# A change to a kernel

A Trainium2 kernel in raw Bass. Each change is traced through the code before it is run; then its result is given, and at the end why.

## The inputs

From the reference program:

~~~python
kernel_name = 'mk_gnn_preln_d4_gnn_r32_9aa2c1'
~~~

The reference program's inputs, by name, type and shape:

~~~text
x: float32 [3125, 256]
src: int32 [50000]
dst: int32 [50000]
edge_attr_5: float32 [50000, 5]
edge_weight: float32 [50000]
L0_gnn_edge_rep: float32 [6250, 256]
L0_gnn_W1: float32 [512, 256]
L0_gnn_g1: float32 [256]
L0_gnn_b1: float32 [256]
L0_gnn_W2a: float32 [256, 512]
L0_gnn_g2a: float32 [512]
L0_gnn_b2a: float32 [512]
L0_gnn_W2b: float32 [512, 256]
L0_gnn_g2b: float32 [256]
L0_gnn_b2b: float32 [256]
L0_gnn_epsilon: float32 []
L1_gnn_lin0_w: float32 [256, 256]
L1_gnn_lin0_b: float32 [256]
L1_gnn_conv_w: float32 [3, 256, 256]
L2_gnn_weight: float32 [256, 256]
L2_gnn_attn_l: float32 [4, 64]
L2_gnn_attn_r: float32 [4, 64]
L3_gnn_W1: float32 [256, 256]
L3_gnn_b1: float32 [256]
L3_gnn_W2: float32 [256, 256]
L3_gnn_b2: float32 [256]
L3_gnn_wa1: float32 [256]
L3_gnn_ba1: float32 [1]
L3_gnn_wa2: float32 [256]
L3_gnn_ba2: float32 [1]
~~~

## The kernel

This version passes the check below. Parts that the changes do not touch are left out, as marked.

~~~python
from contextlib import ExitStack
import concourse.bass as bass
from concourse import mybir
ALU = mybir.AluOpType
ACT = mybir.ActivationFunctionType
F32 = mybir.dt.float32
F32R = mybir.dt.float32r
BF16 = mybir.dt.bfloat16
F16 = mybir.dt.float16
U8 = mybir.dt.uint8
I32 = mybir.dt.int32
AX_X = mybir.AxisListType.X
P = 128
N = 3125
E = 50000
H = 256
NT = -(-N // P)
NP = NT * P
LAST = N - (NT - 1) * P
BLK = 448
NB = -(-N // BLK)
LD = NB * BLK
JH = H // P
NG = 7
# ... lines 25 to 36 left out
SPARE = NP * LD
TINY = 1e-20
HEADS = 4
OC = H // HEADS
XW = H + 2 * HEADS
XE = H + HEADS
GROUPS = ((0, 4), (4, 3))
GROUPS_0 = ((0, 3), (3, 3), (6, 1))
UW = 2 * BLK
# ... lines 46 to 54 left out
LG = 5
AHEAD = 1
DRAIN_AT = 3
NSPLIT = NT // LG
# ... lines 59 to 72 left out
W3 = ((0, P), (P, P), (2 * P, P), (3 * P, BLK - 3 * P))
# ... lines 74 to 95 left out
UNITS = [(pi, *u) for pi in range(5) for u in units_of(pi)]
FIRST = [min(q for q, u in enumerate(UNITS) if u[0] == pi) for pi in range(5)] + [len(UNITS)]
def unit_keys(q):
    pi, gi, _, blocks = UNITS[q]
    return [(groups_of(pi)[gi][0], j, b) for j in range(JH) for b in blocks]
def group_keys(pi, gi):
    return [k for q in range(FIRST[pi], FIRST[pi + 1]) if UNITS[q][1] == gi and UNITS[q][2] == NT - 1 for k in unit_keys(q)]
def group_start(pi, gi):
    return min(q for q in range(FIRST[pi], FIRST[pi + 1]) if UNITS[q][1] == gi)
def psum_plan():
    tg = [(j, g) for g in range(-(-NT // 4)) for j in range(JH)]
    pairs = [(g,) for g in range(-(-NT // 2))]
    dense = [[key for gi in range(len(groups_of(pi))) for key in group_keys(pi, gi)] for pi in range(5)]
    plan = []
    def add(stage, keys, who):
        plan.extend((stage, k, who) for k in keys)
    add("ix", [(0,), (1,), (2,)], "V")
    add("base", [(0,)], "V")
    add("erT", tg, "A")
    add("Q", pairs, "A")
    add("hT", tg, "A")
    add("P", pairs, "A")
    add("mean", [(0,), (1,)], "V")
    add("turn", [(0,)], "A")
    for q in range(FIRST[1]):
        if q + 1 < FIRST[1]:
            add("turn", [(q + 1,)], "A")
        if UNITS[q][2] == NT - 1:
            add("agg0", unit_keys(q), "V")
    add("h2", [(j, b) for j in range(2 * JH) for b in range(NB)], "A")
    add("h3", [(j, b) for j in range(JH) for b in range(NB)], "A")
    add("back0", pairs, "V")
    add("gT1", tg, "A")
    add("x0", [(j, b) for j in range(JH) for b in range(NB)], "A")
    add("x0n", pairs, "V")
    add("dinv", [(g,) for g in range(-(-NT // 4))], "V")
# ... lines 132 to 142 stand in the diff
    add("a1", [(b,) for b in range(NB)], "A")
    add("agg3", dense[4], "V")
    add("back3", pairs, "V")
    return plan
def gnn_kernel(nc, x, src, dst, edge_weight, edge_rep, W1, g1, b1, W2a, g2a, b2a, W2b, g2b, b2b,
               epsilon, lin0_w, lin0_b, conv_w, gat_w, attn_l, attn_r, aW1, ab1, aW2, ab2,
               wa1, ba1, wa2, ba2, out):
    plan = psum_plan()
    number = {(s, k): g for g, (s, k, _) in enumerate(plan)}
    nth, seen = [], {"A": 0, "V": 0}
    for _, _, who in plan:
        seen[who] += 1
        nth.append(seen[who])
# ... lines 156 to 168 left out
    with ExitStack() as ctx:
# ... lines 170 to 174 left out
        pairs = nc.dram_tensor("pairs", (SPARE + NG * P, 2), F32).ap()
# ... lines 176 to 180 left out
        tab_x = nc.dram_tensor("tab_x", (NP, XE), F32).ap()
        tab_l = nc.dram_tensor("tab_l", (NP, HEADS), F32).ap()
        pairs_rows = pairs[0:SPARE].rearrange("(r c) o -> r (c o)", c=LD)
# ... lines 184 to 200 left out
        RA, RB, RC, RD, RE, RF = (k * W_ for k in range(6))
        x_nat = view(RA, NT, H)
        g_nat = view(RB, NT, H)
        gT = view(RC, JH, NP)
# ... lines 205 to 208 left out
        zeros = ring_t[:, 0:BLK]
        R_AT = BLK
# ... lines 211 to 213 left out
        assert PAY2 + 16 * NT <= RING * UW and NCH <= 16 * NT <= BLK
# ... lines 215 to 234 left out
        hot_s = [typed(f"hot_s{k}", reg_at + 4 * at + 2 * k * BLK, KS, BF16) for k in range(8)]; at += 4 * BLK
# ... lines 236 to 262 left out
        DR = (NB - 1) * BLK
# ... lines 264 to 267 left out
        gT2 = view(RF, JH, NP)
        xt_nat, xt_edge = view(RD, NT, XW), view(RD + NT * XW, NT, XE)
        mix = view(RD, NT, H)
        xiT, xj_nat, a1row = view(RD, JH, NP), view(RE, NT, H), view(RF, LD)
# ... lines 272 to 278 left out
        wts = sb("wts", [P, 8 * H + 2 * XW + 6 * H + 6 * H])
# ... lines 280 to 284 left out
        gatw = weight(10 * H, JH, XW)
# ... lines 286 to 311 left out
        prior = sb("prior", [P, P])
# ... lines 313 to 330 left out
        epsc = sb("epsc", [P, 4])
        i_src, i_dst = base_i, tot[:, :].bitcast(I32)
        el = sb("el", [P, NT, HEADS])
        al = sb("al", [P, NT, HEADS])
# ... lines 335 to 348 left out
        filled, drained_v, drained_a = names("filled", "drained_v", "drained_a")
        drained = {"V": drained_v, "A": drained_a}
        ln_var, ln_std, ln_scale, ln_out = names("ln_var", "ln_std", "ln_scale", "ln_out")
# ... lines 352 to 379 left out
        gat_w_ready, xt_stored, gi_ready, gat_loaded, l_stored, x_plus = names(
            "gat_w_ready", "xt_stored", "gi_ready", "gat_loaded", "l_stored", "x_plus")
        edge_l = [sem(f"edge_l{s}") for s in range(NSPLIT)]
        edge_x = [sem(f"edge_x{s}") for s in range(NSPLIT)]
# ... lines 384 to 397 left out
        def empty_bank(eng, g, also=()):
            eng.wait_ge(filled, g + 1)
            return ps[bank_of[g]]
        def tiles_of(key, per):
            return range(key[-1] * per, min(NT, key[-1] * per + per))
# ... lines 403 to 407 left out
        def wait_unit_used(eng, q):
            pi, _, t, _ = UNITS[q]
            if t == NT - 1:
                eng.wait_ge(filled, number[PASSES[pi], unit_keys(q)[-1]] + 1)
# ... lines 412 to 443 left out
        def high_rows(q):
# ... lines 445 to 447 left out
            if pi == 4:
                nc.scalar.wait_ge(att_mul, q - FIRST[4] + 1)
# ... lines 450 to 454 left out
            if pi == 0:
                nc.scalar.activation(high, counted(q)[:, :, 0], ACT.Copy).then_inc(rows_high, 1)
            elif pi == 4:
                nc.scalar.activation(high, att[(q - FIRST[4]) % ROWS][:, 0:w], ACT.Copy).then_inc(rows_high, 1)
            else:
                nc.scalar.activation(high, slot[:, 0:w], ACT.Identity,
                                     scale=dinv[:, t:t + 1]).then_inc(rows_high, 1)
        def low_rows(q):
            pi, _, t, _ = UNITS[q]
# ... lines 464 to 468 left out
            elif pi == 4:
                nc.vector.tensor_tensor(low, att[(q - FIRST[4]) % ROWS][:, 0:w], high, ALU.subtract).then_inc(rows_low, 1)
# ... lines 471 to 473 left out
        def low_pass(pi, skip, drain, beside=lambda u: None):
            groups = range(1, len(groups_of(pi)))
            drains = {group_start(pi, gi) + DRAIN_AT: gi - 1 for gi in groups}
            for q in range(FIRST[pi] + skip, FIRST[pi + 1]):
# ... lines 478 to 480 left out
                beside(q - FIRST[pi])
# ... lines 482 to 484 left out
        def _(sp):
# ... lines 486 to 494 left out
            sp.dma_start(epsc[:, 0:1], epsilon.unsqueeze(0).to_broadcast([P, 1])).then_inc(g_loaded, 16)
# ... lines 496 to 498 left out
            wide = zeros.unsqueeze(1).to_broadcast([P, 2 * NB, BLK])
            for t in range(NT):
                sp.dma_start(pairs_rows[t * P:(t + 1) * P].rearrange("r (a b) -> r a b", a=2 * NB), wide).then_inc(zeroed, 16)
            sp.dma_start(pairs[SPARE:SPARE + NG * P].rearrange("(p a) o -> p (a o)", p=P), zeros[:, 0:2 * NG]).then_inc(zeroed, 16)
            sp.dma_start(weights_rows[LD:NP].rearrange("r (a b) -> r a b", a=NB), wide[0:NP - LD, 0:NB, :]).then_inc(zeroed, 16)
# ... lines 504 to 540 left out
            def load_unit(q):
                pi, _, t, blocks = UNITS[q]
                slot, full, _ = ring_slot(q)
                n, c0 = unit_width(q), blocks[0] * BLK
                if pi == 4:
                    if q < FIRST[4] + RING // 2:
                        wait_unit_used(sp, FIRST[4] - 1)
                    else:
                        sp.wait_ge(att_mul, q - FIRST[4] - RING // 2 + 1)
# ... lines 550 to 555 left out
            def store_turned(q):
                _, _, t, (b,) = UNITS[q]
# ... lines 558 to 561 left out
                sp.wait_ge(drained_a, nth[number["turn", (q,)]])
                sp.dma_start(weights_rows[b * BLK:b * BLK + 3 * P, c0:c0 + n].rearrange("(i p) c -> p i c", p=P),
                             turned[k][:, 0:3, 0:n]).then_inc(turn_stored[k], 16)
                sp.dma_start(weights_rows[b * BLK + 3 * P:(b + 1) * BLK, c0:c0 + n],
                             turned[k][0:BLK - 3 * P, 3, 0:n]).then_inc(turn_stored[k], 16)
            def stream(pi):
# ... lines 568 to 572 left out
                for q in range(FIRST[pi] + (RING if pi == 0 else 0), FIRST[pi + 1]):
# ... lines 574 to 576 left out
                if pi == 0:
                    for q in range(FIRST[1] - RING - TURN_LAG, FIRST[1]):
# ... lines 579 to 587 left out
            sp.dma_start(lin0, lin0_w.rearrange("(j p) n -> p j n", p=P)).then_inc(w_loaded, 16)
            sp.dma_start(gatw[:, :, 0:H], gat_w.rearrange("(j p) n -> p j n", p=P)).then_inc(w_loaded, 16)
            sp.dma_start(w31, aW1.rearrange("(j p) n -> p j n", p=P)).then_inc(w_loaded, 16)
            sp.dma_start(w32, aW2.rearrange("(j p) n -> p j n", p=P)).then_inc(w_loaded, 16)
            for (name, n), v in zip(VECS, (g2a, b2a, g2b, b2b, lin0_b, ab1, wa1)):
                o = V0[name]
                sp.dma_start(vec[:, o:o + n], v.rearrange("(j p) -> p j", p=P)).then_inc(w_loaded, 16)
            sp.dma_start(epsc[:, 1:2], ba1.unsqueeze(0).to_broadcast([P, 1])).then_inc(w_loaded, 16)
# ... lines 596 to 605 stand in the diff
            sp.dma_start(ab2row, ab2.unsqueeze(0).to_broadcast([P, H])).then_inc(gat_loaded, 16)
            sp.dma_start(wa2row, wa2.unsqueeze(0).to_broadcast([P, H])).then_inc(gat_loaded, 16)
            stream(4)
            for k, t0 in enumerate(range(0, NT - 1, OUTT)):
                sp.wait_ge(drained_v, nth[number["back3", ((t0 + OUTT - 1) // 2,)]])
                sp.dma_start(out[t0 * P:(t0 + OUTT) * P].rearrange("(t p) c -> p t c", p=P),
                             x_nat[:, t0:t0 + OUTT, :]).then_inc(stored, 16)
            sp.wait_ge(drained_v, nth[number["back3", (NPAIR - 1,)]])
# ... lines 614 to 617 left out
        def _(pool):
# ... lines 619 to 632 left out
            def add_cell(k):
# ... lines 634 to 637 left out
                pool.indirect_dma_start(pairs, bass.IndirectOffsetOnAxis(ap=ix_c[:, k:k + 1], axis=0),
                                        vals[:, k, :], None, compute_op=ALU.add).then_inc(cell_added, 16)
            def gather(k):
# ... lines 641 to 643 left out
                pool.indirect_dma_start(gp[:, k % 8, :], None, tab_p,
                                        bass.IndirectOffsetOnAxis(ap=s_ix[:, k:k + 1], axis=0)).then_inc(gathered[k % 8], 16)
# ... lines 646 to 657 left out
            for k in range(done, NE):
                add_cell(k)
            pool.memset(i_src[:, :], N).then_inc(gi_cleared, 1)
            pool.memset(i_dst[:, :], N).then_inc(gi_cleared, 1)
            pool.wait_ge(gi_cleared, 2)
            full = (NT - 1) * P
            for ix, dram in ((i_src, src), (i_dst, dst)):
                pool.dma_start(ix[:, 0:NT - 1], dram[0:full].rearrange("(t p) -> p t", p=P)).then_inc(gi_ready, 16)
# ... lines 666 to 680 stand in the diff
        def _(act):
            act_step = Signal(ctx.enter_context(nc.semaphore("act_step")))
            def emptied(ins):
                ins.then_inc(drained_a, 1)
            def layernorm(k, before=lambda q: None, stage=None, dest=None):
                def apply(q):
                    act.wait_ge(ln_scale, k * (NT // LG) + q + 1)
                    for t in range(q * LG, (q + 1) * LG):
                        act.activation(g_nat[:, t, :], x_nat[:, t, :], ACT.Relu, bias=sc[:, 3, t:t + 1],
                                       scale=sc[:, 2, t:t + 1]).then_inc(ln_out, 1)
                    if stage:
                        copy_groups(q * LG // 4)
                copied = [0]
                def copy_groups(upto):
                    for g in range(copied[0], upto):
                        ts = tiles_of((g,), 4)
# ... lines 697 to 704 stand in the diff
                for q in range(NT // LG):
                    before(q)
                    act.wait_ge(ln_var, k * (NT // LG) + q + 1)
                    ts = slice(q * LG, (q + 1) * LG)
                    act.activation(sc[:, 1, ts], sc[:, 0, ts], ACT.Sqrt).then_inc(ln_std, 1)
                    if q:
                        apply(q - 1)
                apply(NT // LG - 1)
# ... lines 713 to 723 stand in the diff
                    bank = empty_bank(act, q)
                    ts = tiles_of((g,), 2)
                    emptied(act.activation(dest[:, ts[0]:ts[-1] + 1, :],
                                           bank[:, 0:len(ts) * H].rearrange("p (t c) -> p t c", c=H), ACT.Copy))
            def load_rows(dst_t, dram, s):
                act.dma_start(dst_t[:, 0:NT - 1, :], nat(dram)).then_inc(s, 16)
                act.dma_start(dst_t[0:48, NT - 1, :], dram[(NT - 1) * P:(NT - 1) * P + 48]).then_inc(s, 16)
                act.dma_start(dst_t[48:LAST, NT - 1, :], dram[(NT - 1) * P + 48:N]).then_inc(s, 16)
# ... lines 732 to 743 left out
            for g in range(-(-NT // 4)):
                ts = tiles_of((g,), 4)
                for j in range(JH):
                    bank = empty_bank(act, number["erT", (j, g)])
                    emptied(act.activation(erT[:, j, ts[0] * P:(ts[-1] + 1) * P], bank[:, 0:len(ts) * P], ACT.Copy))
            load_cells(1)
            copy_pairs("Q", q_nat)
            layernorm(0, stage="hT", dest=gT)
            load_cells(2)
            copy_pairs("P", g_nat)
# ... lines 754 to 756 left out
            act.dma_start(nat(tab_p), g_nat[:, 0:NT - 1, :]).then_inc(tables_stored, 16)
            act.dma_start(tab_p[(NT - 1) * P:(NT - 1) * P + 48], g_nat[0:48, NT - 1, :]).then_inc(tables_stored, 16)
            act.dma_start(tab_p[(NT - 1) * P + 48:N], g_nat[48:LAST, NT - 1, :]).then_inc(tables_stored, 16)
            load_cells(4)
            for i in range(NBAT):
                act.wait_ge(unit_ready, i + 1)
                for c in range(8 * i, 8 * i + 8):
                    wait(act, sorted_n, c - 7)
                    h, u = hot_l[c % 8], unit_hot[i % 2][:, c % 8 * P:(c % 8 + 1) * P]
                    act.activation(h[:, 0:P], u, ACT.Copy, scale=pay1[:, c:c + 1])
                    act.activation(h[:, P:2 * P], u, ACT.Copy, scale=pay2[:, c:c + 1]).then_inc(lanes_ready, 1)
                if i % 3 == 0:
                    load_cells(EARLY + i // 3 + 2)
                if i == 30:
                    act.wait_ge(centred, 2)
                    act.wait_ge(tables_stored, 16 * 4)
                    act.activation(lhs_r[RB][:, :], q_nat, ACT.Copy).then_inc(q_high_ready, 1)
            for i in range(NPASS):
                for q in range(4 * i, 4 * i + 4):
                    act.wait_ge(z_ready, q + 1)
                    act.activation(zsq[q % SQ], zz[q % ZS], ACT.Square).then_inc(sq_ready, 1)
                    for c in (2 * q, 2 * q + 1) if i < NBAT else ():
                        act.activation(dist[c % 2], cols[:, :], ACT.Abs, bias=t_nlo[:, c:c + 1]).then_inc(dist_ready, 1)
                        act.wait_ge(dist_ready, c + 1)
                        wait(act, deg_done, c - 3)
                        act.activation(low[c % 4], dist[c % 2], ACT.Relu, bias=1.0, scale=-1.0).then_inc(low_ready, 1)
# ... lines 783 to 787 left out
            act.activation(gT[:, :, :], gT[:, :, :], ACT.Identity, scale=epsc[:, 3:4]).then_inc(gT_scaled, 1)
            def high_lhs(pi, s, dest, got):
                act.wait_ge(lhs_in, lhs_step(pi, s))
                act.activation(dest, got, ACT.Copy).then_inc(lhs_high, 1)
            def high_step(pi, s):
                ts = slice(s * LG, (s + 1) * LG)
                got = en if pi == 0 else view(lhs_at[pi][1], NT, H)
                high_lhs(pi, s, lhs_split(pi, 0)[:, ts, :], got[:, ts, :])
            def high_pass(pi, skip):
                for q in range(FIRST[pi] + skip, FIRST[pi + 1]):
                    high_rows(q)
            def turn_out(q):
                t, k = UNITS[q][2], turn_slot(q)
                if t % 2 == 0:
                    wait(act, turn_stored[k], 32 * (pair_no[q] // TURN))
                bank = empty_bank(act, number["turn", (q,)])
                n = min(P, LD - t * P)
                emptied(act.activation(turned[k][:, :, t % 2 * P:t % 2 * P + n],
                                       bank.rearrange("p (i c) -> p i c", i=4)[:, :, 0:n], ACT.Copy))
            for q in range(FIRST[1]):
                if q % ROWS == 0 and q // ROWS < NSPLIT:
# ... lines 809 to 812 left out
            for q in range(FIRST[1] - TURN_LEAD, FIRST[1]):
                turn_out(q)
            for stage, dest, nj in (("h2", h2T, 2 * JH), ("h3", h3T, JH)):
                if stage == "h3":
                    act.wait_ge(filled, number["h2", (2 * JH - 1, NB - 1)] + 1)
                for j in range(nj):
                    for b in range(NB):
                        bank = empty_bank(act, number[stage, (j, b)])
                        emptied(act.activation(dest[:, j, b * BLK:(b + 1) * BLK], bank[:, 0:BLK], ACT.Copy))
                    r = j if stage == "h2" else 2 * JH + j
# ... lines 823 to 825 left out
                    for b in range(NB):
                        act.activation(dest[:, j, b * BLK:(b + 1) * BLK], dest[:, j, b * BLK:(b + 1) * BLK], ACT.Relu,
                                       bias=sc[:, 3, j:j + 1], scale=sc[:, 2, j:j + 1]).then_inc(bnn_relu, 1)
            layernorm(1, stage="gT1", dest=gT)
            act.wait_ge(w_loaded, 16 * LOADS)
            act.wait_ge(bnn_relu, 3 * JH * NB)
            act.wait_ge(filled, number["h3", (JH - 1, NB - 1)] + 1)
            for j in range(JH):
                for b in range(NB):
                    bank = empty_bank(act, number["x0", (j, b)])
                    emptied(act.activation(x0T[:, j, b * BLK:(b + 1) * BLK], bank[:, 0:BLK], ACT.Relu,
                                           bias=vec[:, V0["lin0_b"] + j:V0["lin0_b"] + j + 1]))
            for q in range(FIRST[1], FIRST[1] + ROWS):
                high_rows(q)
            for li in range(3):
                for gi in range(NPAIR) if li else ():
                    ts = slice(2 * gi, min(NT, 2 * gi + 2))
                    high_lhs(1 + li, gi, lhs_split(1, 0)[:, ts, :], out_pair[gi % 2][:, 0:ts.stop - ts.start, :])
                high_pass(1 + li, ROWS)
                if li < 2:
                    for q in range(FIRST[2 + li], FIRST[2 + li] + ROWS):
                        high_rows(q)
            layernorm(2, stage="gT2", dest=gT2)
            def exponentials(q):
# ... lines 850 to 856 stand in the diff
            for j in range(JH):
                for b in range(NB):
# ... lines 859 to 869 stand in the diff
                    wait_unit_used(act, FIRST[4] + u - ROWS)
                if gi == 0 and blocks[0] == 0 and t % LG == 0:
                    act.wait_ge(xj_ready, t // LG + 1)
# ... lines 873 to 880 stand in the diff
                high_rows(q)
        @block.tensor
        def _(pe):
            def open_bank(g):
                if prev_of[g] is not None:
                    pe.wait_ge(drained[plan[prev_of[g]][2]], nth[prev_of[g]])
                return ps[bank_of[g]]
            def to_T(stage, src_nat, done, base, behind=None):
                for gi in range(-(-NT // 4)):
                    for j in range(JH):
                        bank = open_bank(number[stage, (j, gi)])
                        ts = tiles_of((gi,), 4)
                        for t in ts:
                            if done is not None:
                                pe.wait_ge(done, base + t + 1)
                            m = pe.transpose(bank[:, (t - ts[0]) * P:(t - ts[0] + 1) * P],
                                             src_nat[:, t, j * P:(j + 1) * P], ident[:, :])
                        m.then_inc(filled, 1)
                    if behind and gi:
                        behind(gi - 1)
                if behind:
                    behind(gi)
            def node_rows(stage, lhs, rhs, width=H, per=2, nk=JH, base=0, block_ready=None):
                for gi in range(-(-NT // per)):
                    bank = open_bank(number[stage, (gi,)])
                    ts = tiles_of((gi,), per)
                    if block_ready:
                        wait_block(block_ready, min(NB - 1, ((ts[-1] + 1) * P - 1) // BLK))
                    for t in ts:
                        for k in range(nk):
                            m = pe.matmul(bank[:, (t - ts[0]) * width:(t - ts[0] + 1) * width],
                                          lhs[:, k, t * P:(t + 1) * P], rhs[:, base + k, :],
                                          start=(k == 0), stop=(k == nk - 1))
                    m.then_inc(filled, 1)
            def wait_block(name, b):
                for b0, nb in groups_of(PASSES.index(name)):
                    if b0 <= b < b0 + nb:
                        pe.wait_ge(drained_v, nth[number[name, (b0, JH - 1, b)]])
            def node_cols(stage, w, rhs, nj, nk, relu_ready=None, block_ready=None):
                for j in range(nj):
                    for b in range(NB):
                        bank = open_bank(number[stage, (j, b)])
# ... lines 923 to 926 left out
                        for k in range(nk):
                            m = pe.matmul(bank[:, 0:BLK], w[:, k, j * P:(j + 1) * P], rhs[:, k, b * BLK:(b + 1) * BLK],
                                          start=(k == 0), stop=(k == nk - 1))
                        m.then_inc(filled, 1)
            def back(stage, src_T, block_ready=None, tail=None, relu_ready=None):
                for gi in range(-(-NT // 2)):
                    bank = open_bank(number[stage, (gi,)])
                    ts = tiles_of((gi,), 2)
                    if block_ready:
                        wait_block(block_ready, min(NB - 1, ((ts[-1] + 1) * P - 1) // BLK))
                    if relu_ready is not None:
                        pe.wait_ge(bnn_relu, relu_ready + min(NB, -(-(ts[-1] + 1) * P // BLK)))
# ... lines 939 to 944 left out
                    m.then_inc(filled, 1)
            def turn(q):
                _, full, n = ring_slot(q)
                pe.wait_ge(full, n)
                bank = open_bank(number["turn", (q,)])
                for i, (o, w) in enumerate(W3):
                    m = pe.transpose(bank[0:w, i * P:(i + 1) * P], counted(q)[:, o:o + w, 1], ident[:, :])
                m.then_inc(filled, 1)
            def dense(pi):
# ... lines 954 to 956 left out
                for q in range(FIRST[pi], FIRST[pi + 1]):
                    if q + 1 < FIRST[1]:
                        turn(q + 1)
                    _, gi, t, blocks = UNITS[q]
                    if gi == 0 and blocks[0] == 0:
                        if pi == 1:
                            pe.wait_ge(drained_v, nth[number["x0n", (t // 2,)]])
                        else:
                            pe.wait_ge(lhs_low, lhs_step(pi, t // LG if pi in (0, 4) else t // 2))
                    pe.wait_ge(rows_low, q + 1)
                    high, low = rows_split(pi, q), low_part(q)
                    for j in range(JH):
                        lhs = [lhs_split(pi, part)[:, t, j * P:(j + 1) * P] for part in range(2)]
                        for part, rows in ((0, high), (0, low), (1, high)):
                            for b in blocks:
# ... lines 972 to 974 left out
                                bank = open_bank(g) if first else ps[bank_of[g]]
                                c = (b - blocks[0]) * BLK
                                m = pe.matmul(bank[:, 0:BLK], lhs[part], rows[:, c:c + BLK], start=first, stop=last)
                                if last:
                                    m.then_inc(filled, 1)
# ... lines 980 to 992 left out
            for f, (flat, ready) in enumerate(((f_dst, (raw_cvt, 1)), (f_src, (raw_cvt, 2)), (raw_w, (raw_ready, 16 * 9)))):
                bank = open_bank(number["ix", (f,)])
# ... lines 995 to 997 left out
                m.then_inc(filled, 1)
            bank = open_bank(number["base", (0,)])
            pe.wait_ge(totals_ready, NT)
            pe.matmul(bank[:, 0:NT], after_p[:, :], tot[:, :], start=True, stop=True)
            pe.matmul(bank[:, 32:32 + NT], ones[:, :], tot[:, :], start=True, stop=True).then_inc(filled, 1)
            group_totals(0)
            pe.wait_ge(er_loaded, 48)
            to_T("erT", er_nat, None, 0)
            pe.wait_ge(w1_signed, 1)
            pe.wait_ge(drained_a, nth[number["erT", (JH - 1, 6)]])
            node_rows("Q", erT, w1, base=JH)
            to_T("hT", g_nat, ln_out, 0)
            pe.wait_ge(drained_a, nth[number["hT", (JH - 1, 6)]])
            node_rows("P", gT, w1)
            group_totals(1)
            for k, nat_t in enumerate((g_nat, q_nat)):
                bank = open_bank(number["mean", (k,)])
                pe.wait_ge(drained_a, nth[number["P" if k == 0 else "Q", (NPAIR - 1,)]])
                for t in range(NT):
                    m = pe.matmul(bank[:, 0:H], ones[:, :], nat_t[:, t, :], start=(t == 0), stop=(t == NT - 1))
                m.then_inc(filled, 1)
            group_totals(2)
            pe.wait_ge(drained_v, nth[number["mean", (1,)]])
# ... lines 1021 to 1052 left out
            def add_q(q):
# ... lines 1054 to 1057 left out
                for k in (2 * q, 2 * q + 1):
                    for part in (q_high, q_lo):
                        m = pe.matmul(ps[4 + q % 2][:, k % 2 * H:(k % 2 + 1) * H], oT[q // 4 % 2][:, k % 8 * P:(k % 8 + 1) * P],
                                      part[:, bass.ds(tiles[k], 1), :], start=part is q_high, stop=part is q_lo)
# ... lines 1062 to 1103 left out
            node_cols("h3", w2b, h2T, JH, 2 * JH, relu_ready=(2 * JH - 1) * NB)
            back("back0", h3T, tail=tail0, relu_ready=(3 * JH - 1) * NB)
            to_T("gT1", g_nat, ln_out, NT)
            pe.wait_ge(drained_a, nth[number["gT1", (JH - 1, 6)]])
            node_cols("x0", lin0, gT, JH, JH)
            pe.wait_ge(drained_a, nth[number["x0", (JH - 1, NB - 1)]])
            pe.wait_ge(sup_tail, 1)
            back("x0n", x0T)
            for gi in range(-(-NT // 4)):
                bank = open_bank(number["dinv", (gi,)])
                ts = tiles_of((gi,), 4)
                for t in ts:
                    m = pe.matmul(bank[:, (t - ts[0]) * P:(t - ts[0] + 1) * P],
                                  dinv[:, t:t + 1].to_broadcast([P, P]), ident[:, :], start=True, stop=True)
                m.then_inc(filled, 1)
            for li in range(3):
                dense(1 + li)
                if li == 0:
# ... lines 1122 to 1136 stand in the diff
            node_cols("xi", w31, gT, JH, JH)
            for b in range(NB):
                bank = open_bank(number["a1", (b,)])
                for k in range(JH):
                    pe.wait_ge(xi_ready, k * NB + b + 1)
                    m = pe.matmul(bank[:, 0:BLK], vec[:, V0["wa1"] + k:V0["wa1"] + k + 1].to_broadcast([P, P]),
                                  xiT[:, k, b * BLK:(b + 1) * BLK], start=(k == 0), stop=(k == JH - 1))
                m.then_inc(filled, 1)
# ... lines 1145 to 1147 left out
        def _(v):
            step = Signal(ctx.enter_context(nc.semaphore("dve_step")))
# ... lines 1150 to 1152 left out
            def emptied(ins):
                ins.then_inc(drained_v, 1)
            def after(g):
                v.wait_ge(drained_v, nth[g])
            def layernorm(k, ready=lambda q: None):
                def scales(q):
                    ts = slice(q * LG, (q + 1) * LG)
                    v.wait_ge(ln_std, k * (NT // LG) + q + 1)
                    do(v.reciprocal(sc[:, 2, ts], sc[:, 1, ts]))
                    v.scalar_tensor_tensor(sc[:, 3, ts], mv[:, ts, 0], -1.0, sc[:, 2, ts], ALU.mult, ALU.mult).then_inc(ln_scale, 1)
                for q in range(NT // LG):
                    ready(q)
                    ts = slice(q * LG, (q + 1) * LG)
                    for t in range(q * LG, (q + 1) * LG):
                        last = v.bn_stats(stats[:, t, :], x_nat[:, t, :])
                    do(last)
                    for t in range(q * LG, (q + 1) * LG):
                        last = v.bn_aggr(mv[:, t, :], stats[:, t, :])
                    do(last)
                    v.tensor_scalar(sc[:, 0, ts], mv[:, ts, 1], BN_EPS, None, ALU.add).then_inc(ln_var, 1)
                    if q:
                        scales(q - 1)
                scales(NT // LG - 1)
            def pair_bank(stage, gi):
                bank = empty_bank(v, number[stage, (gi,)])
                ts = tiles_of((gi,), 2)
                return slice(ts[0], ts[-1] + 1), bank[:, 0:len(ts) * H].rearrange("p (t c) -> p t c", c=H)
            def step_pairs(q):
                return range(-(-q * LG // 2), -(-min(NT, (q + 1) * LG) // 2))
            def add_pairs(stage, pairs):
                for gi in pairs:
                    ts, got = pair_bank(stage, gi)
                    emptied(v.tensor_tensor(x_nat[:, ts, :], x_nat[:, ts, :], got, ALU.add))
                after(number[stage, (pairs[-1],)])
# ... lines 1187 to 1199 left out
            d_bank = empty_bank(v, number["ix", (0,)])
            i_hi, t_dst = scan[0].bitcast(I32), scan[1]
            emptied(v.tensor_copy(t_dst, d_bank[:, 0:NCH]))
# ... lines 1203 to 1209 left out
            s_bank = empty_bank(v, number["ix", (1,)])
            do(v.scalar_tensor_tensor(t_cell, t_dst, float(LD), s_bank[:, 0:NCH], ALU.mult, ALU.add))
            emptied(v.tensor_scalar(i_hi, s_bank[:, 0:NCH], float(PAT), None, ALU.add))
# ... lines 1213 to 1219 left out
            w_bank = empty_bank(v, number["ix", (2,)])
            emptied(v.tensor_copy(t_w, w_bank[:, 0:NCH]))
# ... lines 1222 to 1259 left out
            v.tensor_scalar(epsc[:, 3:4], epsc[:, 0:1], 1.0, None, ALU.add)
# ... lines 1261 to 1267 left out
            bank = empty_bank(v, number["base", (0,)])
# ... lines 1269 to 1274 left out
            emptied(v.scalar_tensor_tensor(at_0, first, float(P), bank[:, 0:NT], ALU.mult, ALU.add))
# ... lines 1276 to 1296 left out
            v.wait_ge(filled, number["erT", (JH - 1, 6)] + 1)
# ... lines 1298 to 1429 left out
            for i in range(NPASS):
# ... lines 1431 to 1437 left out
                for k in range(8 * i, 8 * i + 8):
# ... lines 1439 to 1441 left out
                    at_t = (en, en_odd)[k % 2][:, bass.ds(tiles[k % 8], 1), :]
# ... lines 1443 to 1449 left out
            def low_step(pi, s):
                ts = slice(s * LG, (s + 1) * LG)
# ... lines 1452 to 1455 left out
            def edge_new(s):
                for t in range(s * LG, (s + 1) * LG):
                    last = v.scalar_tensor_tensor(en[:, t, :], nb_row[:, :], cnt[:, t:t + 1], en[:, t, :], ALU.mult, ALU.subtract)
                last.then_inc(lhs_in, 1)
            def drain_agg0(gi):
                for key in group_keys(0, gi):
                    bank = empty_bank(v, number["agg0", key])
                    _, j, b = key
                    bs = slice(b * BLK, (b + 1) * BLK)
                    emptied(v.scalar_tensor_tensor(uT[:, j, bs], bank[:, 0:BLK], neg_a[:, j:j + 1], gT[:, j, bs],
                                                   ALU.mult, ALU.add))
            for s in range(NSPLIT):
# ... lines 1468 to 1473 left out
            low_pass(0, NSPLIT * ROWS, drain_agg0)
            v.wait_ge(gat_loaded, 32)
            for k, (side, j) in enumerate((side, j) for side in range(2) for j in range(JH)):
                do(v.tensor_tensor(attn_tmp[:, 0, :], gatw[:, j, 0:H], attn[:, side, :], ALU.mult))
                v.tensor_reduce(gatw[:, j, XW - (side + 1) * HEADS:XW - side * HEADS],
                                attn_tmp[:, 0, :].rearrange("p (h d) -> p h d", h=HEADS), AX_X, ALU.add).then_inc(gat_w_ready, 1)
                v.wait_ge(gat_w_ready, k + 1)
            for r, (stage, src_T, nj, gam, bet) in enumerate((("h2", h2T, 2 * JH, "g2a", "b2a"), ("h3", h3T, JH, "g2b", "b2b"))):
                for j in range(nj):
                    for b in range(NB):
                        v.wait_ge(drained_a, nth[number[stage, (j, b)]])
                        last = v.bn_stats(stats[:, j * NB + b, :], src_T[:, j, b * BLK:min(N, (b + 1) * BLK)])
                    do(last)
                    do(v.bn_aggr(mv[:, j, :], stats[:, j * NB:(j + 1) * NB, :]))
# ... lines 1488 to 1494 left out
            layernorm(1, lambda q: add_pairs("back0", step_pairs(q)))
            v.wait_ge(filled, number["h3", (JH - 1, NB - 1)] + 1)
            v.memset(x0T[:, :, LD:NP], 0.0)
            v.memset(supT[:, :, LD:NP], 0.0).then_inc(sup_tail, 1)
            v.wait_ge(filled, number["x0", (JH - 1, NB - 1)] + 1)
            for gi in range(NPAIR):
                ts, got = pair_bank("x0n", gi)
                do(v.tensor_copy(lhs_split(1, 0)[:, ts, :], got))
                emptied(v.tensor_tensor(lhs_split(1, 1)[:, ts, :], got, lhs_split(1, 0)[:, ts, :].bitcast(F32),
                                        ALU.subtract))
            wait_turned(v)
            for gi in range(-(-NT // 4)):
                bank = empty_bank(v, number["dinv", (gi,)])
# ... lines 1508 to 1515 left out
                emptied(ins)
            after(number["dinv", (6,)])
            def drain_agg1(li, gi):
                for key in group_keys(1 + li, gi):
                    bank = empty_bank(v, number[f"agg1{li}", key])
                    _, j, b = key
                    bs = slice(b * BLK, (b + 1) * BLK)
                    scale_row = dinv_row[:, bs] if b < NB - 1 else dinv_end
                    do(v.tensor_tensor(supT[:, j, bs], bank[:, 0:BLK], scale_row, ALU.mult))
                    emptied(v.scalar_tensor_tensor(supT[:, j, bs], x0T[:, j, bs], ALPHA, supT[:, j, bs],
# ... lines 1526 to 1532 left out
            for q in range(FIRST[1], FIRST[1] + ROWS):
                low_rows(q)
            for li in range(3):
                low_pass(1 + li, ROWS, lambda gi: drain_agg1(li, gi), add_layers if li == 2 else lambda u: None)
                if li < 2:
                    for q in range(FIRST[2 + li], FIRST[2 + li] + ROWS):
                        low_rows(q)
                for gi in range(NPAIR) if li < 2 else ():
# ... lines 1541 to 1544 left out
                    emptied(v.scalar_tensor_tensor(pair, got, 0.0, lhs_split(1, 0)[:, ts, :].bitcast(F32), ALU.max, ALU.add))
# ... lines 1546 to 1551 left out
            def last_layer(q):
                for gi in step_pairs(q):
                    ts, got = pair_bank("cv2", gi)
                    emptied(v.scalar_tensor_tensor(x_nat[:, ts, :], got, 0.0, x_nat[:, ts, :], ALU.max, ALU.add))
                after(number["cv2", (step_pairs(q)[-1],)])
            layernorm(2, last_layer)
            def logits(q):
                ts = slice(q * LG, (q + 1) * LG)
                v.wait_ge(edge_l[q], 16 * LG)
                v.wait_ge(edge_x[q], 16 * LG)
                do(v.tensor_tensor(al[:, ts, :], el[:, ts, :], xt_edge[:, ts, H:XE], ALU.add))
                do(v.scalar_tensor_tensor(al[:, ts, :], al[:, ts, :], 0.01, al[:, ts, :], ALU.mult, ALU.max))
# ... lines 1564 to 1570 stand in the diff
                do(v.reciprocal(am[:, 1, ts], am[:, 0, ts]))
                do(v.tensor_tensor(al[:, ts, :], al[:, ts, :], bcast(am[:, 1, ts], HEADS), ALU.mult))
# ... lines 1573 to 1578 stand in the diff
                for hd in range(HEADS):
                    last = v.tensor_tensor(x_nat[:, ts, hd * OC:(hd + 1) * OC], x_nat[:, ts, hd * OC:(hd + 1) * OC],
                                           mix[:, ts, 0:OC], ALU.add)
                do(last)
            v.wait_ge(xt_stored, 16 * NSPLIT)
            layernorm(3, mix_heads)
            v.wait_ge(gat_loaded, 64)
            products = [w2a_flat[:, k * H:(k + 1) * H] for k in range(4)] + [w2b[:, 2, :]]
            for s in range(NSPLIT):
                ts = slice(s * LG, (s + 1) * LG)
                for gi in step_pairs(s):
                    pair, got = pair_bank("xj", gi)
                    n = pair.stop - pair.start
                    emptied(v.tensor_tensor(xj_nat[:, pair, :], got, ab2row.unsqueeze(1).to_broadcast([P, n, H]), ALU.add))
# ... lines 1593 to 1596 left out
                for t in range(s * LG, (s + 1) * LG):
                    last = v.tensor_tensor_reduce(products[t % LG], xj_nat[:, t, :], wa2row, 1.0, 0.0, ALU.mult,
                                                  ALU.add, a2[:, t:t + 1])
                do(last)
                v.tensor_scalar(a2[:, ts], a2[:, ts], epsc[:, 2:3], None, ALU.add).then_inc(xj_ready, 1)
                if s:
                    low_step(4, s - 1)
            low_step(4, NSPLIT - 1)
            for j in range(JH):
                for b in range(NB):
                    v.wait_ge(drained_a, nth[number["xi", (j, b)]])
                    bs = slice(b * BLK, (b + 1) * BLK)
                    v.scalar_tensor_tensor(xiT[:, j, bs], xiT[:, j, bs], 0.2, xiT[:, j, bs], ALU.mult,
                                           ALU.max).then_inc(xi_ready, 1)
            def drain_out(gi):
                for key in group_keys(4, gi):
                    bank = empty_bank(v, number["agg3", key])
                    _, j, b = key
                    emptied(v.tensor_copy(outT[:, j, b * BLK:(b + 1) * BLK], bank[:, 0:BLK]))
            def count_att(u):
                q = FIRST[4] + u
# ... lines 1618 to 1622 left out
            for u in range(AHEAD):
                count_att(u)
            for q in range(FIRST[4], FIRST[5]):
                if q == group_start(4, 1) + DRAIN_AT:
                    drain_out(0)
                if q + AHEAD < FIRST[5]:
                    count_att(q + AHEAD - FIRST[4])
# ... lines 1630 to 1655 left out
~~~

## The check

Each version is built for the chip and then run in the instruction-level simulator with its race detector on. The run must end, and the outputs must be finite and agree with the reference within bounds. A version can fail by a data race, a semaphore race, a deadlock, NaN or inf, wrong values, a read of memory that it has not written, or a refusal by the build. The simulator fills memory that was never written with NaN and refuses most reads of bytes that still belong to an earlier tile.

## Change 1, to the kernel above

~~~diff
--- before.py
+++ after.py
@@ -132,11 +132,9 @@
     for li in range(3):
         add(f"agg1{li}", dense[1 + li], "V")
         add(f"cv{li}", pairs, "V")
-    for g in range(-(-NT // 4)):
-        add("gT2", [(j, g) for j in range(JH)], "A")
-        if g:
-            add("xt", [(t,) for t in range(4 * g - 4, 4 * g)], "A")
-    add("xt", [(t,) for t in range(NT - 1 - (NT - 1) % 4, NT)], "A")
+    add("gT2", tg, "A")
+    add("logits", [(0,)], "A")
+    add("xt", pairs, "A")
     add("gT3", tg, "A")
     add("xj", pairs, "V")
     add("xi", [(j, b) for j in range(JH) for b in range(NB)], "A")
@@ -596,10 +594,10 @@
             sp.dma_start(epsc[:, 2:3], ba2.unsqueeze(0).to_broadcast([P, 1])).then_inc(w_loaded, 16)
             for pi in range(4):
                 stream(pi)
+            sp.wait_ge(drained_a, nth[number["logits", (0,)]])
+            sp.dma_start(tab_l.rearrange("(t p) c -> p t c", p=P), xt_nat[:, :, XE:XW]).then_inc(l_stored, 16)
             for s in range(NSPLIT):
-                sp.wait_ge(drained_a, nth[number["xt", ((s + 1) * LG - 1,)]])
-                if s == NSPLIT - 1:
-                    sp.dma_start(tab_l.rearrange("(t p) c -> p t c", p=P), xt_nat[:, :, XE:XW]).then_inc(l_stored, 16)
+                sp.wait_ge(drained_a, nth[number["xt", (((s + 1) * LG - 1) // 2,)]])
                 sp.dma_start(tab_x[s * LG * P:(s + 1) * LG * P].rearrange("(t p) c -> p t c", p=P),
                              xt_nat[:, s * LG:(s + 1) * LG, 0:XE]).then_inc(xt_stored, 16)
             sp.wait_ge(filled, number["h3", (JH - 1, NB - 1)] + 1)
@@ -666,15 +664,13 @@
                 pool.dma_start(ix[0:LAST, NT - 1:NT], dram[full:N].unsqueeze(1)).then_inc(gi_ready, 16)
             pool.wait_ge(gi_ready, 64)
             pool.wait_ge(l_stored, 16)
-            for s in range(NSPLIT):
-                for t in range(s * LG, (s + 1) * LG):
-                    pool.indirect_dma_start(el[:, t, :], None, tab_l,
-                                            bass.IndirectOffsetOnAxis(ap=i_src[:, t:t + 1], axis=0)).then_inc(edge_l[s], 16)
-                if s == 0:
-                    pool.wait_ge(xt_stored, 16 * NSPLIT)
-                for t in range(s * LG, (s + 1) * LG):
-                    pool.indirect_dma_start(xt_edge[:, t, :], None, tab_x,
-                                            bass.IndirectOffsetOnAxis(ap=i_dst[:, t:t + 1], axis=0)).then_inc(edge_x[s], 16)
+            for t in range(NT):
+                pool.indirect_dma_start(el[:, t, :], None, tab_l,
+                                        bass.IndirectOffsetOnAxis(ap=i_src[:, t:t + 1], axis=0)).then_inc(edge_l[t // LG], 16)
+            pool.wait_ge(xt_stored, 16 * NSPLIT)
+            for t in range(NT):
+                pool.indirect_dma_start(xt_edge[:, t, :], None, tab_x,
+                                        bass.IndirectOffsetOnAxis(ap=i_dst[:, t:t + 1], axis=0)).then_inc(edge_x[t // LG], 16)
             pool.wait_ge(ln_out, 4 * NT)
             pool.tensor_tensor(x_nat, x_nat, g_nat, ALU.add).then_inc(x_plus, 1)
         @block.scalar
@@ -697,8 +693,6 @@
                         for j in range(JH):
                             bank = empty_bank(act, number[stage, (j, g)])
                             emptied(act.activation(dest[:, j, ts[0] * P:(ts[-1] + 1) * P], bank[:, 0:len(ts) * P], ACT.Copy))
-                        if stage == "gT2" and g:
-                            copy_rows(g - 1)
                     copied[0] = upto
                 if stage == "hT":
                     act.wait_ge(drained_v, 3)
@@ -713,11 +707,9 @@
                 if stage:
                     copy_groups(-(-NT // 4))
                 if stage == "gT2":
-                    copy_rows(-(-NT // 4) - 1)
-            def copy_rows(g):
-                for t in tiles_of((g,), 4):
-                    bank = empty_bank(act, number["xt", (t,)])
-                    emptied(act.activation(xt_nat[:, t, :], bank[:, 0:XW], ACT.Copy))
+                    bank = empty_bank(act, number["logits", (0,)])
+                    emptied(act.activation(xt_nat[:, :, H:XW], bank[:, 0:NT * (XW - H)].rearrange("p (t c) -> p t c", t=NT), ACT.Copy))
+                    copy_pairs("xt", xt_nat[:, :, 0:H])
             def copy_pairs(stage, dest):
                 for g in range(-(-NT // 2)):
                     q = number[stage, (g,)]
@@ -850,7 +842,12 @@
                 act.wait_ge(exp_in, q + 1)
                 ts = slice(q * LG, (q + 1) * LG)
                 act.activation(al[:, ts, :], al[:, ts, :], ACT.Exp).then_inc(exp_out, 1)
-            layernorm(3, exponentials, "gT3", gT)
+            def exponentials_ahead(q):
+                if q == 0:
+                    exponentials(0)
+                if q + 1 < NSPLIT:
+                    exponentials(q + 1)
+            layernorm(3, exponentials_ahead, "gT3", gT)
             act.wait_ge(x_plus, 1)
             for s in range(NSPLIT):
                 high_step(4, s)
@@ -859,11 +856,12 @@
                     bank = empty_bank(act, number["xi", (j, b)])
                     emptied(act.activation(xiT[:, j, b * BLK:(b + 1) * BLK], bank[:, 0:BLK], ACT.Identity,
                                            bias=vec[:, V0["ab1"] + j:V0["ab1"] + j + 1]))
-            for b in range(NB):
-                bank = empty_bank(act, number["a1", (b,)])
-                emptied(act.activation(a1row[:, b * BLK:(b + 1) * BLK], bank[:, 0:BLK], ACT.Identity,
-                                       bias=epsc[:, 1:2]))
-            act.wait_ge(drained_a, nth[number["a1", (NB - 1,)]])
+            def drain_a1(blocks):
+                for b in blocks:
+                    bank = empty_bank(act, number["a1", (b,)])
+                    emptied(act.activation(a1row[:, b * BLK:(b + 1) * BLK], bank[:, 0:BLK], ACT.Identity,
+                                           bias=epsc[:, 1:2]))
+                act.wait_ge(drained_a, nth[number["a1", (blocks[-1],)]])
             def sigmoid(u):
                 _, gi, t, blocks = UNITS[FIRST[4] + u]
                 if u >= ROWS:
@@ -873,8 +871,11 @@
                 c0, w = blocks[0] * BLK, unit_width(FIRST[4] + u)
                 act.activation(att[u % ROWS][:, 0:w], a1row[:, c0:c0 + w], ACT.Sigmoid,
                                bias=a2[:, t:t + 1]).then_inc(att_sig, 1)
+            first_blocks = sorted({b for q in range(FIRST[4], FIRST[4] + AHEAD) for b in UNITS[q][3]})
+            drain_a1(first_blocks)
             for u in range(AHEAD):
                 sigmoid(u)
+            drain_a1(range(first_blocks[-1] + 1, NB))
             for q in range(FIRST[4], FIRST[5]):
                 if q + AHEAD < FIRST[5]:
                     sigmoid(q + AHEAD - FIRST[4])
@@ -1122,15 +1123,16 @@
                     pe.wait_ge(conv_loaded, 16)
                 node_rows(f"cv{li}", supT, conv, base=li * JH, block_ready=f"agg1{li}")
             pe.wait_ge(gat_w_ready, 2 * JH)
-            def row_group(g):
-                pe.wait_ge(drained_a, nth[number["gT2", (JH - 1, g)]])
-                for t in tiles_of((g,), 4):
-                    bank = open_bank(number["xt", (t,)])
-                    for k in range(JH):
-                        m = pe.matmul(bank[:, 0:XW], gT2[:, k, t * P:(t + 1) * P], gatw[:, k, :],
-                                      start=(k == 0), stop=(k == JH - 1))
-                    m.then_inc(filled, 1)
-            to_T("gT2", g_nat, ln_out, 2 * NT, behind=row_group)
+            to_T("gT2", g_nat, ln_out, 2 * NT)
+            bank = open_bank(number["logits", (0,)])
+            for t in range(NT):
+                if t % 4 == 0:
+                    pe.wait_ge(drained_a, nth[number["gT2", (JH - 1, t // 4)]])
+                for k in range(JH):
+                    m = pe.matmul(bank[:, t * (XW - H):(t + 1) * (XW - H)], gT2[:, k, t * P:(t + 1) * P], gatw[:, k, H:XW],
+                                  start=(k == 0), stop=(k == JH - 1))
+            m.then_inc(filled, 1)
+            node_rows("xt", gT2, gatw[:, :, 0:H])
             to_T("gT3", g_nat, ln_out, 3 * NT)
             pe.wait_ge(drained_a, nth[number["gT3", (JH - 1, 6)]])
             node_rows("xj", gT, w32)
@@ -1564,7 +1566,8 @@
                 do(v.tensor_reduce(am[:, 0, ts], al[:, ts, :], AX_X, ALU.max))
                 v.tensor_tensor(al[:, ts, :], al[:, ts, :], bcast(am[:, 0, ts], HEADS), ALU.subtract).then_inc(exp_in, 1)
             def mix_heads(q):
-                logits(q)
+                if q == 0:
+                    logits(0)
                 ts = slice(q * LG, (q + 1) * LG)
                 v.wait_ge(exp_out, q + 1)
                 do(v.tensor_reduce(am[:, 0, ts], al[:, ts, :], AX_X, ALU.add))
@@ -1573,6 +1576,8 @@
                 for hd in range(HEADS):
                     last = v.tensor_tensor(mix[:, ts, hd * OC:(hd + 1) * OC], xt_edge[:, ts, hd * OC:(hd + 1) * OC],
                                            al[:, ts, hd:hd + 1].to_broadcast([P, LG, OC]), ALU.mult)
+                if q + 1 < NSPLIT:
+                    logits(q + 1)
                 do(last)
                 do(v.tensor_tensor(mix[:, ts, 0:2 * OC], mix[:, ts, 0:2 * OC], mix[:, ts, 2 * OC:H], ALU.add))
                 do(v.tensor_tensor(mix[:, ts, 0:OC], mix[:, ts, 0:OC], mix[:, ts, OC:2 * OC], ALU.add))
~~~

### Trace

1. The hunks in order.
 - Plan: the seven `gT2` groups become `tg`; one bank `("logits",(0,))` and thirteen `xt` pair banks replace 25 `xt` banks.
 - SP: the `tab_l` store moves first, behind the `logits` drain; `tab_x` stores wait on pair banks.
 - Pool: 25 `el` gathers, then a wait, then 25 `xt_edge` gathers; `edge_l` and `edge_x` are indexed by `t // LG`.
 - ACT layernorm: `copy_rows` goes; one `[P,25,8]` copy to `xt_nat[:, :, H:XW]` and `copy_pairs("xt", ...)` come in.
 - ACT tail: `exponentials_ahead`, and `drain_a1` split around the first sigmoid.
 - PE: one logits bank, then `node_rows("xt", ...)`.
 - DVE: `logits(q + 1)` is placed inside `mix_heads(q)`, before `do(last)`.

2. Plan against issue order. With NT = 25 and JH = 2, `tg` lists (0,0),(1,0),(0,1)... to (1,6), 14 keys. `to_T` opens `gi`, then `j`: the same order. PE then opens logits and `xt` 0..12; ACT drains gT2, logits, xt, gT3. `filled` and `drained_a` thus count in plan order. The bank map is left out. Closed as far as printed.

3. Do the new PSUM shapes fit? Logits use 25 × 8 = 200 fp32 columns, 800 bytes. An `xt` pair uses 2 × 256 × 4 = 2048 bytes, exactly one bank. The 25 logits groups share a bank, each with `start=(k == 0)`. The Trainium skill's PSUM page says such a start clears written-bits over the bank but not data, and that only groups open at once damage each other. Here k = 0 and k = 1 of tile t finish before tile t+1 starts, and the columns are disjoint. `t = 0` waits for gT2 (1,0), `t = 24` for (1,6), so `node_rows("xt", gT2, ...)` also finds gT2 complete. `pe.wait_ge(gat_w_ready, 2 * JH)` still guards `gatw[:, k, H:XW]`. Sound.

4. Are the stored bytes written? The logits copy fills columns 256..263 of all 25 tiles; `tab_l` takes 260..263 after its drain. For `tab_x`, s = 0 waits on pair 4//2 = 2 (tiles 4, 5), s = 2 on 14//2 = 7 (tiles 14, 15), s = 4 on 24//2 = 12 (tile 24). Columns 256..259 came earlier with logits. While `tab_l` is read, ACT writes columns 0..255 only. Closed by those indices.

5. Gathers and overlays. `el` gathers follow `l_stored` 16. `xt_edge` gathers follow `xt_stored` 80, which only all five full stores can reach. So gT2 and `xt_nat` are finished with for `xt` before `xt_edge` is filled, wherever its tail lies. `mix` overlays `xt_nat`; its first write comes after `v.wait_ge(xt_stored, 16 * NSPLIT)` and, through `edge_l[0]`, after `l_stored`. Each `edge_l[s]` and `edge_x[s]` gets five increments, 80 in all, which is the wait `16 * LG`. Closed.

6. Can the exponent handshake deadlock? ACT at q = 0 runs exponentials 0 and 1, needing `exp_in` 2. DVE in `mix_heads(0)` issues logits(0), waits `exp_out` 1, later issues logits(1), giving `exp_in` 2, and only then does bn_stats for ACT's `ln_var`. Middle trip q = 2: ACT needs `exp_in` 4, which logits(3) inside `mix_heads(2)` gives before that step's `ln_var`. At q = 4 there is no further logits on either side. No cycle.

7. `drain_a1`. The first unit's blocks are drained, `sigmoid(0)` needs `xj_ready` 1, then the rest are drained. DVE raises `xj_ready` before any `xi_ready`, and a1 needs `xi_ready`, so `sigmoid(0)` has its operand. The second call ends waiting for the last a1 drain before any later sigmoid. Closed.

8. The DVE hunk. `last` is the final multiply of the head loop. The printed sequence is now: `last = v.tensor_tensor(mix..., ALU.mult)`, then `logits(q + 1)`, then `do(last)`. Can `do` stand that far from its instruction? Its body is left out; the uses printed fix its role: it takes an instruction just issued and makes the queue wait for it, with `step = Signal(ctx.enter_context(nc.semaphore("dve_step")))`, one counting semaphore. Counts are therefore handed out in call order, while increments occur in instruction order.

9. By hand for q = 0, with the count at n when the multiply is issued. Inside logits(1): A, `al = el + xt_edge`, gets target n+1; B, the 0.01 multiply and max, gets n+2; R, `tensor_reduce` into `am[:, 0, ts]`, gets n+3. The subtract raises `exp_in`. Then `do(last)` attaches its increment to the earlier multiply and waits for n+4.

 At run time the multiply increments first, giving n+1. The wait after A, for n+1, is met by the multiply alone. B then reads and rewrites `al[:, 5:10, :]` with no completed A behind it. The wait after B, for n+2, needs only the multiply and A, so R reads `al` without B. The wait after R, for n+3, needs multiply, A and B, so the subtract reads `am[:, 0, 5:10]` without R.

10. Does queue order save it? The Trainium skill's Vector engine page says the drain does not make a same-engine read-after-write safe, and reports stale reads without a semaphore, including a statistic from `tensor_reduce`. Each of the three pairs is a write followed by a read of the same bytes, and each wait is one increment short. `exp_in` does not help, since it comes from the subtract itself. The edge waits precede A.

 Is it a semaphore race instead? All increments in this stretch are DVE's own, with the multiply ahead of A on a FIFO queue, so which increment meets each wait is settled. What is missing is the order of the memory accesses. By n+4 all four are counted, so nothing hangs.

11. Trips q = 1, 2 and 3 repeat this for tiles 10..24. At q = 4 no logits follow and `do(last)` is adjacent again. logits(0) is unaffected, as no delayed `do` is pending.

12. Weighing. The PSUM plan, stores, gathers and exponent order hold. The one fault is in `mix_heads(0)`: the delayed `do(last)` shifts every step wait of logits(1) by one, leaving A to B on `al` unordered on every schedule. The first report should be a data race on `al`; a semaphore complaint is second, stale values third. The reservation is that the body of `do` is left out.

Verdict before the run: it fails with a data race (chance of passing: 9 in 100).

### Result

The version failed with a data race.

~~~text
RaceCondition: Single-core race (core 0)
READ(al) without proper synchronization with prior op WRITE(al) which is DVE instruction #3504, but this READ is only synchronized with DVE instructions through #3503.
Prior Instruction I-48389 : DVE TensorTensor wait:S[edge_x1]>=80 out=[dt.float32@al_set+20:[[100, 128], [1, 20]]] in=[dt.float32@el_set+20:[[100, 128], [1, 20]], dt.float32@reg_set+27356:[[38400, 128], [260, 5], [1, 4]]] op=AluOpType.add  update:S[dve_step]++1
Current Instruction I-48391 : DVE TensorScalarPtr wait:S[dve_step]>=408 out=[dt.float32@al_set+20:[[100, 128], [1, 20]]] in=[dt.float32@al_set+20:[[100, 128], [1, 20]], 0.01, dt.float32@al_set+20:[[100, 128], [1, 20]]] op0=AluOpType.mult reverse0=False op1=AluOpType.max reverse1=False apply_transpose=False is_tensor_scalar_addr=False is_scalar_tensor_tensor=True is_tensor_tensor_scan=False negate_second_output=False  update:S[dve_step]++1
~~~

## Trying a fix

Steps 8 and 9 found it: #3504 is add A in `logits(1)`, and the `dve_step` 408 wait on I-48391, its reader B, reaches only #3503. The repair tried here closes the pending `do(last)` before `logits(q + 1)` issues; no other printed `do` stands apart from its instruction.

~~~diff
--- before.py
+++ after.py
@@ -1577,7 +1577,7 @@
                     last = v.tensor_tensor(mix[:, ts, hd * OC:(hd + 1) * OC], xt_edge[:, ts, hd * OC:(hd + 1) * OC],
                                            al[:, ts, hd:hd + 1].to_broadcast([P, LG, OC]), ALU.mult)
+                do(last)
                 if q + 1 < NSPLIT:
                     logits(q + 1)
-                do(last)
                 do(v.tensor_tensor(mix[:, ts, 0:2 * OC], mix[:, ts, 0:2 * OC], mix[:, ts, 2 * OC:H], ALU.add))
                 do(v.tensor_tensor(mix[:, ts, 0:OC], mix[:, ts, 0:OC], mix[:, ts, OC:2 * OC], ALU.add))
~~~

With `do(last)` next to the multiply, each wait in `logits(q + 1)` counts its own producer, and the later adds on `mix` remain behind the multiply. The number of step increments is unchanged, and `exp_in` is still raised before the `ln_var` of the same step, so no cycle appears. The remaining risk is a fault after `logits(1)`, such as in `drain_a1` or the overlays of `xt_edge`, which the first report hid; the printed waits cover these. Chance of passing: 90 in 100.

The patched version passed the check.

The run confirms that the patched version passes the whole check, so no second fault showed behind the first; it was not run on a chip. The patch cures the fault: each wait again counts its own producer. It gives up only the overlap of the last head multiply's completion with `logits(q + 1)`, which still runs ahead of the head sums. That no hunk hides a fault of its own was not tested separately.

## Why change 1 failed

The rule is that a wait on a counting semaphore orders a read behind its producer only if its target cannot be met before the producer has finished: the increments it needs must include the producer's own, or one that is ordered after the producer's completion. The body of `do` is left out, so it is a reading of its uses that targets are taken at the call while counts rise as instructions finish.

Before the change `logits(q)` stood first in `mix_heads(q)`, with no `do` pending, so each target there matched its own instruction.

A chip would be exposed too, as step 10 argues; wrong output there was not run.

The trace in hindsight. The forecast was right. Step 9 decided it, and the run reported the first of its three short waits. The other two were not reported, since the run stopped at the first; the patched version has neither, because no `do` is pending across `logits(q + 1)`.

Step 8 rested on the left-out body of `do`; the report and the passing run fit its reading. Step 2 left the bank map unseen, and the patched version keeps that plan and passes.

To carry over. When a call that issues counted steps is moved between an instruction and the helper that counts and waits for it, pair increments in issue order with targets in call order: each wait in between can be met one instruction early.
